# A change to a kernel

A Trainium2 kernel in Tile for eight cores. Each change is traced through the code before it is run; then its result is given, and at the end why.

## The inputs

From the reference program:

~~~python
kernel_name = 'mk_decoder_preln_d1_seqx_r4_526f86'
~~~

The reference program's inputs, by name, type and shape, before any split over the cores:

~~~text
x: bfloat16 [4, 512, 512]
ctx_2048: bfloat16 [4, 512, 512]
L0_attn_Wq: bfloat16 [512, 512]
L0_attn_Wk: bfloat16 [128, 512]
L0_attn_Wv: bfloat16 [128, 512]
L0_attn_Wo: bfloat16 [512, 512]
L0_ffn_w_gate: bfloat16 [2048, 512]
L0_ffn_w_up: bfloat16 [2048, 512]
L0_ffn_w_down: bfloat16 [512, 2048]
~~~

## The kernel

This version passes the check below.

~~~python
import numpy as np
from concourse import bass, mybir
from concourse.masks import make_identity
BF = mybir.dt.bfloat16
F32 = mybir.dt.float32
F16 = mybir.dt.float16
ACT = mybir.ActivationFunctionType
ALU = mybir.AluOpType
AX = mybir.AxisListType
MANUAL = {mybir.EngineType.SP}
GROUPS = [list(range(8))]
NEG = -1e30
MAGIC = 1536.0
EPS = 1e-5
def input_shard_spec():
    c8 = ("core_a", "core_b", "hbm")
    return {
        "x": (("core_a", "core_b"), None, None),
        "ctx_2048": (("core_a", "core_b"), None, None),
        "L0_ffn_w_gate": (c8, None),
        "L0_ffn_w_up": (c8, None),
        "L0_ffn_w_down": (None, c8),
    }
def kernel(tc, ins, outs):
    nc = tc.nc
    out = outs[0]
    V, S, G, T_ = nc.vector, nc.scalar, nc.gpsimd, nc.tensor
    from contextlib import ExitStack
    with ExitStack() as es:
        cp = es.enter_context(tc.sbuf_pool(name="const", bufs=1))
        wk = es.enter_context(tc.sbuf_pool(name="work", bufs=2))
        w1 = es.enter_context(tc.sbuf_pool(name="work1", bufs=1))
        pp = es.enter_context(tc.sbuf_pool(name="probs", bufs=5))
        ps_x = es.enter_context(tc.psum_pool(name="ps_x", bufs=3))
        ps_s = es.enter_context(tc.psum_pool(name="ps_s", bufs=2))
        ps_o = es.enter_context(tc.psum_pool(name="ps_o", bufs=1))
        xn = cp.tile([128, 4, 512], BF, name="xn")
        for t in range(4):
            (nc.sync if t % 2 == 0 else nc.scalar).dma_start(
                out=xn[:, t], in_=ins["x"][0, t * 128:(t + 1) * 128, :])
        wnat = {}
        for n, q in (("L0_attn_Wk", nc.scalar), ("L0_attn_Wq", nc.sync), ("L0_attn_Wv", nc.scalar)):
            o = ins[n].shape[0]
            wnat[n] = cp.tile([128, o // 128, 512], BF, name=n)
            q.dma_start(out=wnat[n][:], in_=ins[n][:, :].rearrange("(t p) i -> p t i", p=128))
        fw = cp.tile([128, 3, 1024], BF, name="fw")
        nc.scalar.dma_start(out=fw[:, 0].rearrange("p (t i) -> p t i", t=2),
                            in_=ins["L0_ffn_w_gate"][:, :].rearrange("(t p) i -> p t i", p=128))
        nc.sync.dma_start(out=fw[:, 1].rearrange("p (t i) -> p t i", t=2),
                          in_=ins["L0_ffn_w_up"][:, :].rearrange("(t p) i -> p t i", p=128))
        nc.scalar.dma_start(out=fw[:, 2].rearrange("p (t i) -> p t i", t=4),
                            in_=ins["L0_ffn_w_down"][:, :].rearrange("(t p) i -> p t i", p=128))
        wo = cp.tile([128, 4, 512], BF, name="wo")
        nc.sync.dma_start(out=wo[:], in_=ins["L0_attn_Wo"][:, :].rearrange("(t p) i -> p t i", p=128))
        pid = nc.partition_id()
        par = pid % 2
        xo = cp.tile([128, 2, 512], BF, name="xo")
        co = cp.tile([128, 2, 512], BF, name="co")
        for dst, src in ((xo, ins["x"]), (co, ins["ctx_2048"])):
            v = src[0, :, :].rearrange("(t s w p) f -> s w p t f", t=2, s=2, w=2)
            for s in range(2):
                nc.sync.dma_start(out=dst[64 * s:64 * s + 64, :, :], in_=v[s, bass.ds(par, 1)])
        coz = cp.tile([128, 2, 2, 512], BF, name="coz")
        vc = ins["ctx_2048"][0, :, :].rearrange("(t s w p) f -> s w p t f", t=2, s=2, w=2)
        for s in range(2):
            nc.sync.dma_start(out=coz[64 * s:64 * s + 64, :, s, :], in_=vc[s, bass.ds(par, 1)])
        ident = cp.tile([128, 128], BF, name="ident")
        make_identity(nc, ident[:])
        nhalf = cp.tile([128, 1], F32, name="nhalf")
        G.memset(nhalf[:], -0.5)
        warm = cp.tile([128, 1], F32, name="warm")
        S.activation(warm[:], nhalf[:], ACT.Exp)
        wkT = cp.tile([128, 4, 8, 32], BF, name="wkT")
        V.memset(wkT[:].rearrange("p k g d -> p (k g) d").bitcast(F32)[:, :, 8:16], 0.0)
        wqT = cp.tile([128, 4, 4, 8, 32], BF, name="wqT")
        V.memset(wqT[:].rearrange("p k j g d -> p (k j g) d").bitcast(F32)[:, :, 8:16], 0.0)
        def layernorm_stats(src, n, tag):
            st = wk.tile([128, n, 6], F32, name="st" + tag)
            mv = wk.tile([128, n, 2], F32, name="mv" + tag)
            rs = wk.tile([128, n], F32, name="rs" + tag)
            for t in range(n):
                V.bn_stats(st[:, t], src(t))
                V.bn_aggr(mv[:, t], st[:, t])
            V.tensor_scalar(rs[:], mv[:, :, 1], EPS, None, ALU.add)
            G.tensor_tensor(rs[:], rs[:], nhalf[:], ALU.pow)
            return mv, rs
        xl = xn
        xlT = cp.tile([128, 4, 512], BF, name="xlT")
        ident16 = cp.tile([128, 128], F16, name="ident16")
        V.tensor_copy(ident16[:], ident[:])
        ones = cp.tile([128, 128], F32, name="ones")
        V.memset(ones[:], 1.0)
        ones_b = cp.tile([128, 128], BF, name="ones_b")
        V.memset(ones_b[:], 1.0)
        qT = [cp.tile([128, 4, 4, 64], BF, name="qT%d" % s) for s in range(2)]
        kT = [cp.tile([128, 4, 512], BF, name="kT%d" % s) for s in range(2)]
        own = xlT[:].rearrange("p k (t w q) -> p k t w q", t=4, w=2)
        def qk(s):
            pm = ps_x.tile([128, 512], F32, name="x")
            for k in range(4):
                T_.matmul(pm[:], wkT[:, k, 4 * s:4 * s + 4, :], xlT[:, k, :], start=(k == 0), stop=False)
            T_.matmul(pm[:], e16[:].rearrange("p c d -> p (c d)"), onerow[:], start=False, stop=True)
            for c in range(4):
                if c % 2:
                    V.tensor_scalar(kT[s][:, c], pm[:], cm[:, c:c + 1], None, ALU.mult)
                else:
                    S.activation(kT[s][:, c], pm[:], ACT.Copy, scale=cm[:, c:c + 1])
            yield
            pm = ps_s.tile([128, 4, 4, 64], F32, name="s")
            for jj in range(4):
                for k in range(4):
                    T_.matmul(pm[:, jj], wqT[:, k, jj, 4 * s:4 * s + 4, :], own[:, k, :, bass.ds(par, 1), :],
                              start=(k == 0), stop=(k == 3))
                if jj % 2:
                    (V.tensor_copy if jj == 1 else S.copy)(
                        qT[s][:, :, jj - 1:jj + 1, :].rearrange("p t j q -> p j t q"), pm[:, jj - 1:jj + 1])
                yield
        woT = cp.tile([128, 4, 512], BF, name="woT")
        def v_and_rest():
            pm = ps_x.tile([128, 4, 128], F32, name="x")
            for t in range(4):
                for k in range(4):
                    T_.matmul(pm[:, t], xlT[:, k, t * 128:(t + 1) * 128], wvT[:, k], start=(k == 0), stop=(k == 3))
            S.copy(vp[:, :, :, 0:16], pm[:].rearrange("p t (g d) -> p t g d", d=16))
            yield
            for T in range(2):
                pt = ps_s.tile([128, 4, 128], BF, name="s")
                for nb in range(4):
                    T_.transpose(pt[:, nb], co[:, T, nb * 128:(nb + 1) * 128], ident[:])
                S.copy(vT[:, T, :, :, 0:64], pt[:].rearrange("p n (h c) -> p n h c", h=2))
                yield
            for k in range(4):
                pt = ps_s.tile([128, 4, 128], BF, name="s")
                for ob in range(4):
                    T_.transpose(pt[:, ob], wo[:, ob, k * 128:(k + 1) * 128], ident[:])
                S.copy(woT[:, k].rearrange("p (b o) -> p b o", b=4), pt[:])
                yield
        def max_pass(T, s, res):
            for t2 in range(2):
                t = 2 * T + t2
                W = (t + 1) * 128
                npk = 2 if t < 2 else 1
                for jp0 in range(0, 2, npk):
                    for c in range(4):
                        st = ps_x.tile([128, npk, W], F32, name="x")
                        for i in range(npk):
                            T_.matmul(st[:, i], qT[s][:, t, 2 * (jp0 + i):2 * (jp0 + i) + 2, :],
                                      kT[s][:, c, 0:W], start=True, stop=(T == 1))
                            if T == 0:
                                T_.matmul(st[:, i, W - 128:W], sel[:, 0:2, :], mk, start=False, stop=True)
                        if T == 0:
                            V.tensor_reduce(mxh[T][:, s, t2, jp0:jp0 + npk, c, 16], st[:], axis=AX.X,
                                            op=ALU.max, negate=True)
                        else:
                            jk = wk.tile([128, 512], BF, name="jk")
                            V.tensor_tensor_reduce(jk[:, 0:W], st[:, 0], mq[:, 512 - W:512], -1.0, 3e38,
                                                   ALU.add, ALU.min, mxh[T][:, s, t2, jp0, c, 16:17])
                        yield
            q2 = wk.tile([128, 2, 4, 64], BF, name="q2_%d" % s)
            pt = ps_x.tile([128, 4, 128], BF, name="x")
            for t2 in range(2):
                for jp in range(2):
                    T_.transpose(pt[:, t2 * 2 + jp], mxh[T][:, s, t2, jp].rearrange("p c d -> p (c d)"), ident[:])
            V.tensor_tensor(q2[:].rearrange("p t j q -> p (t j q)"), pt[:].rearrange("p a b -> p (a b)"),
                            qT[s][:, 2 * T:2 * T + 2].rearrange("p t j q -> p (t j q)"), ALU.add)
            res[s] = q2
            yield
        def exp_pass(T, s, res, on):
            q2 = res[s]
            ot = ps_o.tile([128, 4, 4, 17], F32, name="o")
            state = {"first": True}
            last = 2 * T + 1
            def pv(k, cs, pr):
                for i, c in enumerate(cs):
                    g = 4 * s + c
                    for j in range(4):
                        if k < last:
                            T_.matmul(ot[:, c, j, :], pr[:, i, j * 128:j * 128 + 128], vp[:, k, g, :],
                                      start=state["first"], stop=False, skip_group_check=True)
                        else:
                            T_.matmul(ot[64:128, c, j, :], pr[:, i, j * 64:j * 64 + 64], vp[:, k, g, :],
                                      start=False, stop=True, skip_group_check=True)
                        state["first"] = False
            pend = []
            for k in range(2 * T + 2):
                for c0 in range(0, 4, 2):
                    cs = (c0, c0 + 1)
                    ks = slice(k * 128, (k + 1) * 128)
                    st = ps_s.tile([128, 2, 512], F32, name="s")
                    pr = pp.tile([128, 2, 512], BF, name="p")
                    if k < last:
                        sv = st[:].rearrange("p i (j t q) -> p i j t q", j=4, t=2)
                        for i, c in enumerate(cs):
                            T_.matmul(sv[:, i], kT[s][:, c, ks], q2[:].rearrange("p t j q -> p j t q"),
                                      start=True, stop=(k < last - 1))
                        for i in range(2 if k == last - 1 else 0):
                            T_.matmul(sv[:, i, :, 0, :], mk, sel[:], start=False, stop=True)
                        S.activation(pr[:], st[:], ACT.Exp, scale=0.25)
                    else:
                        for i, c in enumerate(cs):
                            T_.matmul(st[:, i, 0:256], kT[s][:, c, ks], q2[:, 1], start=True, stop=False)
                        for i in range(2):
                            T_.matmul(st[:, i, 0:256], mk, sel[:], start=False, stop=True)
                        S.activation(pr[:, :, 0:256], st[:, :, 0:256], ACT.Exp, scale=0.25)
                    pend.append((k, cs, pr))
                    yield
                    if len(pend) > 1:
                        pv(*pend.pop(0))
                        yield
            while pend:
                pv(*pend.pop(0))
                yield
            ov = ot[:].rearrange("p c j d -> p (c j) d")
            rr = wk.tile([128, 16], F32, name="rr")
            V.reciprocal(rr[:], ov[:, :, 16])
            V.tensor_tensor(on[:, s * 256:(s + 1) * 256].rearrange("p (a d) -> p a d", d=16), ov[:, :, 0:16],
                            rr[:].unsqueeze(2).to_broadcast([128, 16, 16]), ALU.mult)
            yield
        x3 = cp.tile([128, 2, 512], F32, name="x3")
        def cross(T, on):
            pt = ps_x.tile([128, 4, 128], BF, name="x")
            for k in range(4):
                T_.transpose(pt[:, k], on[:, k * 128:(k + 1) * 128], ident[:])
            oT = wk.tile([128, 4, 128], BF, name="oT")
            S.copy(oT[:], pt[:])
            yield
            pm = ps_x.tile([128, 512], F32, name="x")
            for k in range(4):
                T_.matmul(pm[:], oT[:, k], woT[:, k], start=(k == 0), stop=(k == 3))
            x2 = wk.tile([128, 512], F32, name="x2")
            V.tensor_tensor(x2[:], pm[:], xo[:, T], ALU.add)
            mv, rs = layernorm_stats(lambda _: x2[:], 1, "b")
            qx = wk.tile([128, 512], BF, name="qx")
            V.tensor_scalar(qx[:], x2[:], mv[:, 0, 0:1], rs[:, 0:1], ALU.subtract, ALU.mult)
            yield
            nm = wk.tile([128, 2, 4], F32, name="nm")
            dg = w1.tile([128, 2, 4, 128], BF, name="dg")
            for mb in range(4):
                sts = [ps_x.tile([128, 512], F32, name="x") for _ in range(2)]
                for hh in range(2):
                    T_.matmul(sts[hh][:], qx[:, mb * 128:(mb + 1) * 128], coz[:, T, hh, :], start=True, stop=True)
                for hh in range(2):
                    V.tensor_reduce(nm[:, hh, mb:mb + 1], sts[hh][:], axis=AX.X, op=ALU.max, negate=True)
                    V.tensor_scalar(dg[:, hh, mb], ident[:], nm[:, hh, mb:mb + 1], None, ALU.mult)
                yield
            rn = wk.tile([128, 4, 2, 64], BF, name="rn")
            def normalise(hh, ot):
                rx = wk.tile([128, 4], F32, name="rx")
                V.reciprocal(rx[:], ot[:, :, 64])
                V.tensor_tensor(rn[:, :, hh], ot[:, :, 0:64], rx[:].unsqueeze(2).to_broadcast([128, 4, 64]), ALU.mult)
            def pv(ot, hh, nb, pr):
                for mb in range(4):
                    T_.matmul(ot[:, mb], pr[:, mb * 128:mb * 128 + 128], vT[:, T, nb, hh],
                              start=(nb == 0 and mb == 0), stop=(nb == 3), skip_group_check=True)
            if T == 0:
                ots = [ps_x.tile([128, 4, 65], F32, name="x") for _ in range(2)]
                prev = None
                for nb in range(5):
                    if nb < 4:
                        pr = pp.tile([128, 2, 512], BF, name="p")
                        st = ps_s.tile([128, 2, 512], F32, name="s")
                        for hh in range(2):
                            T_.matmul(st[:, hh], coz[:, T, hh, nb * 128:(nb + 1) * 128], qx[:], start=True, stop=False)
                        for hh in range(2):
                            T_.matmul(st[:, hh], ones_b[:], dg[:, hh], start=False, stop=True)
                        S.activation(pr[:], st[:], ACT.Exp, scale=0.125)
                        yield
                    if nb > 0:
                        for hh in range(2):
                            pv(ots[hh], hh, nb - 1, prev[:, hh])
                        yield
                    prev = pr
                for hh in range(2):
                    normalise(hh, ots[hh])
                yield
            else:
                pend = []
                for hh in range(2):
                    ot = ps_o.tile([128, 4, 65], F32, name="o")
                    for nb in range(4):
                        st = ps_x.tile([128, 512], F32, name="x")
                        T_.matmul(st[:], coz[:, T, hh, nb * 128:(nb + 1) * 128], qx[:], start=True, stop=False)
                        T_.matmul(st[:], ones_b[:], dg[:, hh], start=False, stop=True)
                        pr = pp.tile([128, 2, 512], BF, name="p")
                        S.activation(pr[:, 0], st[:], ACT.Exp, scale=0.125)
                        pend.append((ot, hh, nb, pr[:, 0]))
                        if len(pend) > 2:
                            pv(*pend.pop(0))
                        yield
                    while pend:
                        pv(*pend.pop(0))
                    normalise(hh, ot)
                yield
            pt = ps_x.tile([128, 4, 128], BF, name="x")
            for mb in range(4):
                T_.transpose(pt[:, mb], rn[:, mb].rearrange("p h c -> p (h c)"), ident[:])
            V.tensor_tensor(x3[:, T], x2[:], pt[:].rearrange("p a b -> p (a b)"), ALU.add)
            yield
        wq_all = cp.tile([128, 3, 8, 1024], BF, name="wq_all")
        fwT = cp.tile([128, 3, 1024], BF, name="fwT")
        asum = cp.tile([128, 4], F32, name="asum")
        G.memset(asum[:], 0.0)
        tot_all = cp.tile([128, 8, 4], F32, name="tot_all")
        wsc = cp.tile([128, 4], F32, name="wsc")
        thr = cp.tile([128, 2, 4], F32, name="thr")
        junk = w1.tile([128, 1024], BF, name="junk")
        def w_abs(m):
            S.activation(junk[:], fw[:, m], ACT.Abs, accum_out=asum[:, m:m + 1])
        def w_sum():
            pm = ps_x.tile([128, 4], F32, name="x")
            T_.matmul(pm[:], ones[:], asum[:], start=True, stop=True)
            tot = cp.tile([128, 4], F32, name="tot")
            V.tensor_copy(tot[:], pm[:])
            with tc.collective(replica_groups=GROUPS, shared_outs=[tot_all[:]], sems=1, stream="tot") as cc:
                (recv,) = cc.sems
                inc = cc.remote_dma_broadcast_einops(tot_all[:], tot[:], remote_sem=recv, repeat="R p f -> S p R f")
                cc.wait_inc(recv, inc, acquire=[tot_all[:]])
            yield
        def w_transpose():
            for m in range(3):
                if m < 2:
                    pt = ps_s.tile([128, 4, 2, 128], BF, name="s")
                    for k in range(4):
                        for ob in range(2):
                            T_.transpose(pt[:, k, ob], fw[:, m, ob * 512 + k * 128:ob * 512 + (k + 1) * 128], ident[:])
                else:
                    pt = ps_s.tile([128, 2, 4, 128], BF, name="s")
                    for ii in range(2):
                        for ob in range(4):
                            T_.transpose(pt[:, ii, ob], fw[:, m, ob * 256 + ii * 128:ob * 256 + (ii + 1) * 128], ident[:])
                S.copy(fwT[:, m], pt[:].rearrange("p a b c -> p (a b c)"))
                yield
        def w_ternary():
            V.tensor_reduce(wsc[:], tot_all[:].rearrange("p r f -> p f r"), axis=AX.X, op=ALU.add)
            V.tensor_scalar(wsc[:], wsc[:], 1.0 / 1048576.0, EPS, ALU.mult, ALU.add)
            V.tensor_scalar(thr[:, 0], wsc[:], 0.5, None, ALU.mult)
            V.tensor_scalar(thr[:, 1], wsc[:], -0.5, None, ALU.mult)
            for m in range(3):
                neg = w1.tile([128, 1024], BF, name="neg")
                pos = w1.tile([128, 1024], BF, name="pos")
                V.tensor_scalar(neg[:], fwT[:, m], thr[:, 1, m:m + 1], None, ALU.is_lt)
                V.tensor_scalar(pos[:], fwT[:, m], thr[:, 0, m:m + 1], None, ALU.is_gt)
                V.tensor_tensor(fwT[:, m], pos[:], neg[:], ALU.subtract)
                with tc.collective(replica_groups=GROUPS, shared_outs=[wq_all[:, m]], sems=1, stream="w%d" % m) as cc:
                    (recv,) = cc.sems
                    inc = cc.remote_dma_broadcast_einops(wq_all[:, m], fwT[:, m], remote_sem=recv,
                                                         repeat="R p f -> S p R f")
                    cc.wait_inc(recv, inc, acquire=[wq_all[:, m]])
                yield
        def ffn(T):
            mv, rs = layernorm_stats(lambda _: x3[:, T], 1, "c")
            xc = w1.tile([128, 512], F32, name="xc")
            V.tensor_scalar(xc[:], x3[:, T], mv[:, 0, 0:1], None, ALU.subtract)
            sc = wk.tile([128, 8], F32, name="sc")
            V.tensor_reduce(sc[:, 0:1], xc[:], axis=AX.X, op=ALU.max, apply_absolute_value=True)
            V.tensor_scalar(sc[:, 1:2], sc[:, 0:1], rs[:], 1.0 / 127.0, ALU.mult, ALU.mult)
            V.tensor_scalar(sc[:, 1:2], sc[:, 1:2], EPS, None, ALU.add)
            V.reciprocal(sc[:, 2:3], sc[:, 1:2])
            V.tensor_tensor(sc[:, 2:3], sc[:, 2:3], rs[:], ALU.mult)
            xq = wk.tile([128, 512], F16, name="xq")
            V.tensor_scalar(xq[:], xc[:], sc[:, 2:3], MAGIC, ALU.mult, ALU.add)
            V.tensor_scalar(sc[:, 3:4], sc[:, 1:2], wsc[:, 0:1], 0.5, ALU.mult, ALU.mult)
            V.scalar_tensor_tensor(sc[:, 4:5], sc[:, 1:2], wsc[:, 1:2], sc[:, 3:4], ALU.mult, ALU.mult)
            yield
            pt = ps_x.tile([128, 4, 128], F16, name="x")
            for k in range(4):
                T_.transpose(pt[:, k], xq[:, k * 128:(k + 1) * 128], ident16[:])
            xqT = wk.tile([128, 4, 128], BF, name="xqT")
            V.tensor_scalar(xqT[:], pt[:], -MAGIC, 127.0, ALU.add, ALU.min)
            yield
            h = wk.tile([128, 4, 512], BF, name="h")
            am = wk.tile([128, 4], F32, name="am")
            for oc in range(4):
                gu = []
                st2 = ps_s.tile([128, 2, 512], F32, name="s")
                for m in range(2):
                    st = st2[:, m]
                    w = wq_all[:, m].rearrange("p r (k o) -> p k r o", k=4)
                    for k in range(4):
                        T_.matmul(st, xqT[:, k], w[:, k, 2 * oc:2 * oc + 2, :], start=(k == 0), stop=(k == 3))
                    gu.append(st)
                th = w1.tile([128, 512], F32, name="th")
                S.activation(th[:], gu[0], ACT.Tanh, scale=sc[:, 3:4])
                a = wk.tile([128, 512], F32, name="a")
                V.scalar_tensor_tensor(a[:], th[:], 1.0, gu[0], ALU.add, ALU.mult)
                V.scalar_tensor_tensor(h[:, oc], a[:], sc[:, 4:5], gu[1], ALU.mult, ALU.mult)
                V.tensor_reduce(am[:, oc:oc + 1], h[:, oc], axis=AX.X, op=ALU.max, apply_absolute_value=True)
                yield
            V.tensor_reduce(sc[:, 5:6], am[:], axis=AX.X, op=ALU.max)
            V.tensor_scalar(sc[:, 6:7], sc[:, 5:6], 1.0 / 127.0, EPS, ALU.mult, ALU.add)
            V.reciprocal(sc[:, 7:8], sc[:, 6:7])
            dsc = wk.tile([128, 1], F32, name="dsc")
            V.tensor_scalar(dsc[:], sc[:, 6:7], wsc[:, 2:3], None, ALU.mult)
            hqT = wk.tile([128, 16, 128], BF, name="hqT")
            pms = [ps_o.tile([128, 256], F32, name="o"), ps_x.tile([128, 256], F32, name="x")]
            def down(hf, oc):
                for i in range(oc * 4, oc * 4 + 4):
                    w0 = (i % 2) * 512 + hf * 256
                    T_.matmul(pms[hf][:], hqT[:, i], wq_all[:, 2, i // 2, w0:w0 + 256], start=(i == 0), stop=(i == 15))
            for oc in range(5):
                if oc < 4:
                    hq = wk.tile([128, 512], F16, name="hq")
                    V.tensor_scalar(hq[:], h[:, oc], sc[:, 7:8], MAGIC, ALU.mult, ALU.add)
                    pt = ps_x.tile([128, 4, 128], F16, name="x")
                    for k in range(4):
                        T_.transpose(pt[:, k], hq[:, k * 128:(k + 1) * 128], ident16[:])
                    V.tensor_scalar(hqT[:, oc * 4:oc * 4 + 4], pt[:], -MAGIC, 127.0, ALU.add, ALU.min)
                if oc > 0:
                    down(0, oc - 1)
                yield
            y = wk.tile([128, 512], BF, name="y")
            ov = out[:, :, :].rearrange("b (t s w p) f -> t s p b w f", t=2, s=2, w=2)
            for hf in range(2):
                f = slice(hf * 256, hf * 256 + 256)
                for oc in range(4 if hf else 0):
                    down(1, oc)
                V.scalar_tensor_tensor(y[:, f], pms[hf][:], dsc[:], x3[:, T, f], ALU.mult, ALU.add)
                if T == 0:
                    ya = w1.tile([128, 8, 256], BF, name="ya%d" % hf)[:]
                else:
                    ya = (wo[:] if hf else fw[:, 0:2]).rearrange("p m (a f) -> p (m a) f", f=256)
                with tc.collective(replica_groups=GROUPS, shared_outs=[ya], sems=1, stream="y%d%d" % (T, hf)) as cc:
                    (recv,) = cc.sems
                    inc = cc.remote_dma_broadcast_einops(ya, y[:, f], remote_sem=recv, repeat="R p f -> S p R f")
                    cc.wait_inc(recv, inc, acquire=[ya])
                yv = ya.rearrange("p (b w) f -> p b w f", w=2)
                for s in range(2):
                    for w in range(2):
                        (nc.sync if s == 0 else nc.scalar).dma_start(out=ov[T, s][:, :, w, f],
                                                                     in_=yv[64 * s:64 * s + 64, :, w, :])
            yield
        def run(*streams):
            while True:
                for i, (g, n) in enumerate(streams):
                    for _ in range(n):
                        try:
                            next(g)
                        except StopIteration:
                            if i == 0:
                                return
                            break
        def step(g, n):
            for _ in range(n):
                next(g)
        def seq(*gens):
            for g in gens:
                yield from g
        on = [wk.tile([128, 512], BF, name="on") for _ in range(2)]
        q2a, q2b = {}, {}
        with tc.manual_schedule(engines={mybir.EngineType.PE, mybir.EngineType.Activation}):
            pt = ps_x.tile([128, 4, 128], BF, name="x")
            for k in range(4):
                T_.transpose(pt[:, k], wnat["L0_attn_Wk"][:, 0, k * 128:(k + 1) * 128], ident[:])
            S.copy(wkT[:, :, :, 0:16], pt[:].rearrange("p k (g d) -> p k g d", d=16))
            for t in range(4):
                mv, rs = layernorm_stats(lambda _: xn[:, t], 1, "a%d" % t)
                V.tensor_scalar(xl[:, t], xn[:, t], mv[:, 0, 0:1], rs[:], ALU.subtract, ALU.mult)
                pt = ps_s.tile([128, 4, 128], BF, name="s")
                for k in range(4):
                    T_.transpose(pt[:, k], xl[:, t, k * 128:(k + 1) * 128], ident[:])
                V.tensor_copy(xlT[:, :, t * 128:(t + 1) * 128], pt[:])
            cm = cp.tile([128, 4], F32, name="cm")
            G.memset(cm[:], 0.0)
            for c in range(4):
                G.memset(cm[32 * c:32 * c + 32, c:c + 1], 1.0)
            e16 = cp.tile([1, 4, 32], BF, name="e16")
            onerow = cp.tile([1, 512], BF, name="onerow")
            G.memset(e16[:], 0.0)
            G.memset(e16[:, :, 16:17], 1.0)
            G.memset(onerow[:], 1.0)
            mxh = [cp.tile([128, 2, 2, 2, 4, 32], BF, name="mxh%d" % T) for T in range(2)]
            for T in range(2):
                G.memset(mxh[T][:].rearrange("p a b c d e -> p (a b c d e)").bitcast(F32), 0.0)
            bq = cp.tile([128, 192], BF, name="bq")
            mq = cp.tile([128, 512], BF, name="mq")
            G.memset(bq[:].bitcast(F32), 0.0)
            for i in range(2):
                v = bq[64 * i:64 * i + 64]
                G.affine_select(out=v, in_=v, compare_op=ALU.is_ge, fill=NEG, base=64,
                                pattern=[[-1, 192]], channel_multiplier=1)
            G.memset(mq[:].bitcast(F32), 0.0)
            G.tensor_copy(mq[:, 384:512], bq[:, bass.ds(64 - par * 64, 128)])
            mk = mq[:, 384:512]
            sel = cp.tile([128, 4, 64], BF, name="sel")
            G.tensor_copy(sel[:], ident[:, 0:64].unsqueeze(1).to_broadcast([128, 4, 64]))
            vp = cp.tile([128, 4, 8, 17], BF, name="vp")
            G.memset(vp[:, :, :, 16:17], 1.0)
            vT = cp.tile([128, 2, 4, 2, 65], BF, name="vT")
            G.memset(vT[:, :, :, :, 64:65], 1.0)
            for hh in range(2):
                for T in range(2):
                    G.memset(coz[64 - 64 * hh:128 - 64 * hh, T, hh].bitcast(F32), 0.0)
            for k in range(4):
                pt = ps_x.tile([128, 4, 128], BF, name="x")
                for ob in range(4):
                    T_.transpose(pt[:, ob], wnat["L0_attn_Wq"][:, ob, k * 128:(k + 1) * 128], ident[:])
                S.copy(wqT[:, k, :, :, 0:16].rearrange("p j g d -> p g j d"),
                              pt[:].rearrange("p b (g j d) -> p (b g) j d", g=2, j=4))
            w_abs(0)
            q0 = qk(0)
            next(q0)
            w_abs(1)
            for _ in q0:
                pass
            w_abs(2)
            wvT = cp.tile([128, 4, 128], BF, name="wvT")
            pt = ps_x.tile([128, 4, 128], BF, name="x")
            for k in range(4):
                T_.transpose(pt[:, k], wnat["L0_attn_Wv"][:, 0, k * 128:(k + 1) * 128], ident[:])
            S.copy(wvT[:], pt[:])
        with tc.manual_schedule(engines=MANUAL):
            m00, m01, m10, m11 = [max_pass(T, s, q) for T, q in ((0, q2a), (1, q2b)) for s in range(2)]
            x0, x1 = cross(0, on[0]), cross(1, on[1])
            f0, f1 = ffn(0), ffn(1)
            pro = seq(qk(1), v_and_rest(), w_transpose())
            run((m00, 2), (pro, 1), (w_sum(), 1))
            for _ in range(2):
                next(pro)
            e00 = exp_pass(0, 0, q2a, on[0])
            run((e00, 1), (m01, 1), (pro, 1))
            run((m01, 1), (pro, 1))
            wt = w_ternary()
            run((exp_pass(0, 1, q2a, on[0]), 1), (m10, 1), (pro, 1))
            run((pro, 1))
            run((m10, 1), (wt, 1))
            step(x0, 2)
            e10 = exp_pass(1, 0, q2b, on[1])
            run((m11, 1), (e10, 1))
            run((e10, 1))
            run((wt, 1))
            step(x0, 4)
            e11 = exp_pass(1, 1, q2b, on[1])
            run((x0, 1), (e11, 1))
            run((e11, 1))
            step(x1, 2)
            step(f0, 2)
            step(x1, 4)
            run((x1, 1))
            step(f0, 4)
            step(f1, 2)
            step(f0, 5)
            step(f1, 4)
            run((f0, 1))
            run((f1, 1))
~~~

## The check

Each version is built for the chip and then run in the instruction-level simulator with its race detector on. The run must end, and the outputs must be finite and agree with the reference within bounds. A version can fail by a data race, a semaphore race, a deadlock, NaN or inf, wrong values, a read of memory that it has not written, or a refusal by the build. The simulator fills memory that was never written with NaN and refuses most reads of bytes that still belong to an earlier tile. Tile gives a tile its slot at its first write; tiles of one tag take their slots in the order in which the code first writes them, while other ready work may be reordered; a deadlock over slots is found when the kernel is built.

## Change 1, to the kernel above

~~~diff
--- before.py
+++ after.py
@@ -302,7 +302,8 @@
         G.memset(asum[:], 0.0)
         tot_all = cp.tile([128, 8, 4], F32, name="tot_all")
         wsc = cp.tile([128, 4], F32, name="wsc")
-        thr = cp.tile([128, 2, 4], F32, name="thr")
+        mgc = cp.tile([128, 1], F32, name="mgc")
+        G.memset(mgc[:], MAGIC)
         junk = w1.tile([128, 1024], BF, name="junk")
         def w_abs(m):
             S.activation(junk[:], fw[:, m], ACT.Abs, accum_out=asum[:, m:m + 1])
@@ -316,31 +317,23 @@
                 inc = cc.remote_dma_broadcast_einops(tot_all[:], tot[:], remote_sem=recv, repeat="R p f -> S p R f")
                 cc.wait_inc(recv, inc, acquire=[tot_all[:]])
             yield
-        def w_transpose():
-            for m in range(3):
-                if m < 2:
-                    pt = ps_s.tile([128, 4, 2, 128], BF, name="s")
-                    for k in range(4):
-                        for ob in range(2):
-                            T_.transpose(pt[:, k, ob], fw[:, m, ob * 512 + k * 128:ob * 512 + (k + 1) * 128], ident[:])
-                else:
-                    pt = ps_s.tile([128, 2, 4, 128], BF, name="s")
-                    for ii in range(2):
-                        for ob in range(4):
-                            T_.transpose(pt[:, ii, ob], fw[:, m, ob * 256 + ii * 128:ob * 256 + (ii + 1) * 128], ident[:])
-                S.copy(fwT[:, m], pt[:].rearrange("p a b c -> p (a b c)"))
-                yield
+        rws = cp.tile([128, 4], F32, name="rws")
         def w_ternary():
             V.tensor_reduce(wsc[:], tot_all[:].rearrange("p r f -> p f r"), axis=AX.X, op=ALU.add)
             V.tensor_scalar(wsc[:], wsc[:], 1.0 / 1048576.0, EPS, ALU.mult, ALU.add)
-            V.tensor_scalar(thr[:, 0], wsc[:], 0.5, None, ALU.mult)
-            V.tensor_scalar(thr[:, 1], wsc[:], -0.5, None, ALU.mult)
+            V.reciprocal(rws[:], wsc[:])
+            yield
             for m in range(3):
-                neg = w1.tile([128, 1024], BF, name="neg")
-                pos = w1.tile([128, 1024], BF, name="pos")
-                V.tensor_scalar(neg[:], fwT[:, m], thr[:, 1, m:m + 1], None, ALU.is_lt)
-                V.tensor_scalar(pos[:], fwT[:, m], thr[:, 0, m:m + 1], None, ALU.is_gt)
-                V.tensor_tensor(fwT[:, m], pos[:], neg[:], ALU.subtract)
+                pt = ps_s.tile([128, 8, 128], BF, name="s")
+                for i in range(8):
+                    c0 = (i % 2) * 512 + i // 2 * 128 if m < 2 else (i % 4) * 256 + i // 4 * 128
+                    T_.transpose(pt[:, i], fw[:, m, c0:c0 + 128], ident[:])
+                t16 = wk.tile([128, 1024], F16, name="t16")
+                S.activation(t16[:], pt[:].rearrange("p a b -> p (a b)"), ACT.Identity, scale=rws[:, m:m + 1],
+                             bias=mgc[:])
+                t1 = wk.tile([128, 1024], BF, name="t1")
+                V.tensor_scalar(t1[:], t16[:], -MAGIC, 1.0, ALU.add, ALU.min)
+                V.tensor_scalar(fwT[:, m], t1[:], -1.0, None, ALU.max)
                 with tc.collective(replica_groups=GROUPS, shared_outs=[wq_all[:, m]], sems=1, stream="w%d" % m) as cc:
                     (recv,) = cc.sems
                     inc = cc.remote_dma_broadcast_einops(wq_all[:, m], fwT[:, m], remote_sem=recv,
@@ -512,33 +505,33 @@
             m00, m01, m10, m11 = [max_pass(T, s, q) for T, q in ((0, q2a), (1, q2b)) for s in range(2)]
             x0, x1 = cross(0, on[0]), cross(1, on[1])
             f0, f1 = ffn(0), ffn(1)
-            pro = seq(qk(1), v_and_rest(), w_transpose())
+            pro = seq(qk(1), v_and_rest())
             run((m00, 2), (pro, 1), (w_sum(), 1))
             for _ in range(2):
                 next(pro)
+            wt = w_ternary()
             e00 = exp_pass(0, 0, q2a, on[0])
             run((e00, 1), (m01, 1), (pro, 1))
             run((m01, 1), (pro, 1))
-            wt = w_ternary()
-            run((exp_pass(0, 1, q2a, on[0]), 1), (m10, 1), (pro, 1))
+            e01 = exp_pass(0, 1, q2a, on[0])
+            run((e01, 1), (m10, 1), (pro, 1))
             run((pro, 1))
-            run((m10, 1), (wt, 1))
+            run((m10, 1), (wt, 0))
             step(x0, 2)
             e10 = exp_pass(1, 0, q2b, on[1])
-            run((m11, 1), (e10, 1))
+            e11 = exp_pass(1, 1, q2b, on[1])
+            run((m11, 1), (e10, 1), (wt, 1))
             run((e10, 1))
             run((wt, 1))
             step(x0, 4)
-            e11 = exp_pass(1, 1, q2b, on[1])
-            run((x0, 1), (e11, 1))
             run((e11, 1))
             step(x1, 2)
+            run((x0, 1))
+            step(x1, 4)
             step(f0, 2)
-            step(x1, 4)
             run((x1, 1))
+            step(f1, 2)
             step(f0, 4)
-            step(f1, 2)
-            step(f0, 5)
             step(f1, 4)
             run((f0, 1))
             run((f1, 1))
~~~

### Trace

1. Hunks in order.
   - Hunk 1: `thr` goes. `mgc` [128,1] F32 arrives in pool `const`, set by `G.memset(mgc[:], MAGIC)`.
   - Hunk 2: `w_transpose` goes. `rws` [128,4] arrives. `w_ternary` now transposes `fw` into tag "s" of `ps_s`, rounds on ScalarE into `t16` (F16), clamps into `t1` and `fwT[:, m]`, then broadcasts. It has four yields instead of three. `neg` and `pos` go.
   - Hunk 3: `pro` loses its third part. `wt` steps during `m11`/`e10`, `e11` runs before the rest of `x0`, and the `x1`/`f0`/`f1` steps are rearranged.

2. New names: who writes them first? `mgc` is written by a GpSimd memset at definition, and it lies in SBUF. `rws` is written whole by `V.reciprocal(rws[:], wsc[:])` before the yield. `wsc` has four columns. Column 3 comes from `asum`, which was zeroed, so it equals EPS and its reciprocal is about 1e5, finite and unused. `tot_all` is acquired in `w_sum`. That generator is stepped in round 1 of `run((m00, 2), (pro, 1), (w_sum, 1))`, long before `wt` starts.

3. Does anything still use the removed names? `thr`, `neg` and `pos` appear only in the old `w_ternary`. `fwT` was filled by `w_transpose`; it is now written by `V.tensor_scalar(fwT[:, m], t1[:], -1.0, None, ALU.max)`, over all 1024 columns, before the broadcast reads it.

4. Index map. The old tile for m < 2 put (k, ob) at 2k+ob from column ob*512+k*128. The new formula gives i=0: 0, i=1: 512, i=2: 128, i=7: 512+384=896, the same. For m=2 the old (ii, ob) sat at 4ii+ob from ob*256+ii*128. The new one gives i=3: 768, i=4: 128, i=7: 768+128=896, the same. The layout that `ffn` reads from `wq_all` is unchanged.

5. PSUM size. `pt` is 8*128*2 = 2048 bytes, one bank. Tag "s" slots are sized by [128,2,512] F32, 4096 bytes, so two slots take four banks. With three for "x" and one for "o", the total stays at eight. Eight bf16 transposes into one bank do not accumulate, and each fills aligned pairs; the Trainium skill's page on PSUM says such a transpose overwrites.

6. Operand legality. ScalarE reads PSUM bf16 and writes F16 to SBUF, with scale and bias as [128,1] SBUF F32 operands. The Trainium skill's ScalarE page states that scale and bias may be per-partition pointers in `func(scale * in + bias)`. `Identity` is a cheap function. VectorE then runs SBUF to SBUF.

7. Is the ternary value right? Near 1536 the fp16 spacing is 1, so writing w/wsc+1536 to F16 rounds to an integer. Subtracting MAGIC and applying min 1 gives an integer, and max -1 closes the clamp. For w/wsc=0.7 the result is 1; for -0.4 it is 0; for 3.2 it is 3, then 1; for -2.6 it is -3, exact in bf16, then -1. A tie at 1536.5 goes to even 1536, giving 0, and 1535.5 also gives 1536; the old strict comparisons gave 0 too.

8. Can the intermediate fp32 rounding flip weights? The fp32 spacing there is 2^-13, so only ratios within about 6e-5 of 0.5 can change. Weights are bf16, spaced by about 2^-8 near a ratio of 0.5, so at most a rare single bf16 value falls in that window. That would affect a very small share of weights, a minor error.

9. Yields of `pro`: 5 from `qk(1)` and 7 from `v_and_rest`, 12 in all. `m00` has 8+1=9 yields; at two per round, round 5 ends it before `pro` steps, so `pro` has had 4. Two explicit `next(pro)` calls bring it to 6, which includes the write of `vp`; no StopIteration escapes. `e00` has 4+3+1+1=9 yields, so the remaining 6 steps of `pro` end inside that run. Later `run((pro, 1))` returns at once. `woT` and `vT` are written before `step(x0, 2)`.

10. `run((m10, 1), (wt, 0))` steps `wt` zero times. `m11` has 16+1=17 rounds, so `wt` finishes during the first five. In round 2 `wt` takes an "s" slot between two `st` tiles of `e10`. Each `st` is drained by its own exp, and `pt` by the Identity activation, which needs only `rws` and `mgc`. No tile in the "s" ring waits on a later one, so no slot cycle arises there.

11. Step counts. `cross(0)` yields 2+4+8+1+1=16: steps 2 and 4, then a run. `cross(1)` yields 2+4+1+1=8: 2, 4, run. `ffn` yields 2+4+5+1=12: 2, 4, run for both. No bare `next` runs out.

12. Data order. `step(x1, 2)` follows `run((e11, 1))`, so `on[1]` is complete. `step(f0, 2)` follows `run((x0, 1))`, so `x3[:, 0]` is written. `step(f1, 2)` follows `run((x1, 1))`. `e11` is only created earlier; its `q2 = res[s]` executes at the first `next`, after `m11` stored `q2b[1]`.

13. Single-buffer tags. `dg`: `x0` writes it in its 4 steps and reads it in `run((x0, 1))`; `x1` writes it in `step(x1, 4)` after that. `xc`: `f0` finishes with it before its first yield. `th` is consumed within each trip. Tag "o" goes `e00`, `e01`, `e10`, `e11`, two tiles of `x1`, `f0`, `f1`, each drained before the next first write. `f1` takes no "o" tile before `f0` ends.

14. Tag "x": `ots` in `x0` hold two of three slots, but `x0` now runs alone, and its scores use "s". After normalise the slots free. `pms[1]` of `f0` is first written after the four `pt` tiles. `h`, `sc`, `x2` and `qx` have two buffers for two live users.

15. Collectives: tot, w0, w1, w2, y00, y01, y10, y11 keep their order on every core. `fw` is reused as `ya` by `y10`; its reads in `w_ternary` come earlier in code, and the range is declared as `shared_outs=[ya]`. The protocol behind that declaration is not printed.

16. Space. `t16` and `t1` add 2*2*2048 = 8192 bytes and `neg`/`pos` return 4096. Const is near 132000, work 57000, work1 16384, probs 10240: about 195500 of roughly 212992 bytes, with over 15 KiB spare.

17. Weighing. No certain fault was found. The riskiest new access is the "s" tile of `w_ternary` amid `e10`, closed by its activation that reads it without waiting on a later tile. The remaining doubt is rounding at ratios near one half and slot behaviour under reordering. The forecast is a pass.

Verdict before the run: it passes the check (chance of passing: 82 in 100).

### Result

The version was refused by the build.

~~~text
ValueError: Not enough space for pool "probs" with 10 kb per partition, max_allocated=0 in MemoryType.SB. There was 7.4375 kb per partition left
Pool allocated at kernel.py:38
~~~

## Trying a fix

The message says that pool `probs` needs 10 KiB per partition: tag "p" holds [128, 2, 512] BF, 2048 bytes, with `bufs=5`. After the earlier pools 7.4375 KiB, 7616 bytes, is left, so 2624 bytes are missing. Recounted, `const` takes 131936, `work` 56896 and `work1` 16384 bytes. Step 16 has nearly these terms, but with `probs` they sum to about 215500, not 195500. The change set this off by placing `t16` and `t1` in `wk`: two 2048-byte tiles, each doubled by `bufs=2`, cost 8192 bytes, while `neg` and `pos` returned 4096 from `work1`. A repair must free at least 2624 bytes. Moving one tile to `w1` frees only 2048; moving both frees 4096. These short-lived tiles need no second buffer, and shrinking `probs` would touch both attentions.

~~~diff
--- before.py
+++ after.py
@@ -329,8 +329,8 @@
                     c0 = (i % 2) * 512 + i // 2 * 128 if m < 2 else (i % 4) * 256 + i // 4 * 128
                     T_.transpose(pt[:, i], fw[:, m, c0:c0 + 128], ident[:])
-                t16 = wk.tile([128, 1024], F16, name="t16")
+                t16 = w1.tile([128, 1024], F16, name="t16")
                 S.activation(t16[:], pt[:].rearrange("p a b -> p (a b)"), ACT.Identity, scale=rws[:, m:m + 1],
                              bias=mgc[:])
-                t1 = wk.tile([128, 1024], BF, name="t1")
+                t1 = w1.tile([128, 1024], BF, name="t1")
                 V.tensor_scalar(t1[:], t16[:], -MAGIC, 1.0, ALU.add, ALU.min)
                 V.tensor_scalar(fwT[:, m], t1[:], -1.0, None, ALU.max)
~~~

With both tiles in `w1`, 7616 + 4096 = 11712 bytes are left for the 10240 of `probs`, a spare of 1472. The next `t16` now waits for the `t1` op that reads the last one, and the next `t1` for its `fwT` op; neither waits on anything later, so no slot cycle arises. What remains is what the refusal hid: rounding near a ratio of one half and the rearranged steps, which look sound. Chance of passing: 88 in 100.

The patched version passed the check.

The pass confirms that the space was the fault and that no second one lay behind it in this check; the patched version was not run on a chip. It cures the fault, since the pools now fit. It gives up the second buffers of `t16` and `t1`, an overlap between consecutive matrices in `w_ternary`. In change 1 as refused, writing `t1` into `junk`, idle after `w_abs(2)`, would by itself free 4096 bytes.

## Why change 1 failed

All SBUF pools that are open together must fit in one partition, and in this kernel each tag costs its largest tile times its pool's `bufs`. The Trainium skill's SBUF page gives about 208 KiB usable. The first kernel fitted because its scratch, `neg` and `pos`, lay in single-buffered `work1`. The change's net growth was 4128 bytes, against 1504 spare before it.

On a chip. The build refuses this version, so no program exists and nothing reaches a chip.

The trace in hindsight. Step 16 went wrong in its last addition. Its four terms are near enough, but 132000 + 57000 + 16384 + 10240 is 215624, already over the limit that the step itself names. The total was accepted without being added again, although the step had just noted 8192 bytes of growth against a return of 4096. A second addition would have shown the refusal before the run.

Step 11 is also false, without effect here. `cross(1)` yields once per `nb`, eight times over two `hh`, so it has 2+4+8+1+1 = 16 yields and not 8. The explicit steps still take six, and `run((x1, 1))` takes the rest. The pass of the patched version agrees that no bare `next` runs out.

To carry over. When a change adds tiles, enlarges them or moves them between pools, multiply the largest tile of each tag by its buffers, add all SBUF pools that are open together in bytes against the partition limit, and add the printed terms a second time before calling the space free.
